# A change to a kernel

A Trainium2 kernel in raw Bass. Each change is traced through the code before it is run; then its result is given, and at the end why.

## The inputs

The reference program's inputs, by name, type and shape:

~~~text
x: float32 [64, 32, 256]
ctx_1024: float32 [64, 257, 256]
L0_xattn_Wq: float32 [256, 256]
L0_xattn_bq: float32 [256]
L0_xattn_Aq: float32 [8, 256]
L0_xattn_Bq: float32 [256, 8]
L0_xattn_Wk: float32 [256, 256]
L0_xattn_bk: float32 [256]
L0_xattn_Ak: float32 [8, 256]
L0_xattn_Bk: float32 [256, 8]
L0_xattn_Wv: float32 [256, 256]
L0_xattn_bv: float32 [256]
L0_xattn_Av: float32 [8, 256]
L0_xattn_Bv: float32 [256, 8]
L0_xattn_Wo: float32 [256, 256]
L0_xattn_bo: float32 [256]
L0_xattn_Ao: float32 [8, 256]
L0_xattn_Bo: float32 [256, 8]
L0_attn_ln1_g: float32 [256]
L0_attn_ln1_b: float32 [256]
L0_attn_ln2_g: float32 [256]
L0_attn_ln2_b: float32 [256]
L0_attn_tm_mu_k: float32 [256]
L0_attn_tm_mu_v: float32 [256]
L0_attn_tm_mu_r: float32 [256]
L0_attn_time_decay: float32 [256]
L0_attn_time_first: float32 [256]
L0_attn_Wk: float32 [256, 256]
L0_attn_Wv: float32 [256, 256]
L0_attn_Wr: float32 [256, 256]
L0_attn_Wo: float32 [256, 256]
L0_attn_router_w: float32 [256, 8]
L0_attn_cm_mu_k: float32 [8, 256]
L0_attn_cm_mu_r: float32 [8, 256]
L0_attn_eWk: float32 [8, 256, 512]
L0_attn_eWv: float32 [8, 512, 256]
L0_attn_eWr: float32 [8, 256, 256]
L0_ffn_w1s: float32 [256, 1024]
L0_ffn_w2s: float32 [256, 1024]
L0_ffn_w3s: float32 [1024, 256]
L0_ffn_W1: float32 [8, 256, 1024]
L0_ffn_W2: float32 [8, 256, 1024]
L0_ffn_W3: float32 [8, 1024, 256]
L0_ffn_Wg: float32 [256, 8]
~~~

## The kernel

This version passes the check below. Parts that the changes do not touch are left out, as marked.

~~~python
from contextlib import ExitStack
import concourse.bass as bass
from concourse import mybir
P = 128
F32 = mybir.dt.float32
BF16 = mybir.dt.bfloat16
I32 = mybir.dt.int32
U32 = mybir.dt.uint32
ALU = mybir.AluOpType
ACT = mybir.ActivationFunctionType
AX = mybir.AxisListType.X
EPS = 1e-5
# ... lines 13 to 15 left out
class Step:
    def __init__(self, trip, offset, ring):
        self.trip, self.offset, self.ring = trip, offset, ring
        self.n = trip * ring + offset
        self.slot = offset % ring
        self.lap = trip + offset // ring
    def back(self, k, count):
        s = Step(self.trip, self.offset - k, self.ring)
        return s if not isinstance(s.n, int) or 0 <= s.n < count else None
# ... lines 25 to 33 left out
def need(eng, sem, value):
    if not isinstance(value, int) or value > 0:
        eng.wait_ge(sem, value)
class Order:
    def __init__(self, eng, sem, per, step=0):
        self.eng, self.sem, self.per, self.step, self.k = eng, sem, per, step, 0
    def then(self, ins):
        ins.then_inc(self.sem, 1)
        self.k += 1
    def settle(self):
        self.eng.drain()
# ... lines 45 to 49 left out
def perceiver_block(nc, x_in, ctx_in, Wq, bq, Aq, Bq, Wk, bk, Ak, Bk, Wv, bv, Av, Bv, Wo, bo, Ao, Bo,
                    ln1_g, ln1_b, ln2_g, ln2_b, mu_k, mu_v, mu_r, decay, first, tWk, tWv, tWr, tWo,
                    router_w, cm_mu_k, cm_mu_r, eWk, eWv, eWr, w1s, w2s, w3s, W1, W2, W3, Wg, out):
    BATCH, S, D = x_in.shape
    T = ctx_in.shape[1]
    KD = D // P
    G = BATCH * S // P
# ... lines 57 to 72 left out
    with cx, nc.allow_non_contiguous_dma(reason="per-channel vectors, one element a partition"):
        def sb(name, shape, dt=F32, where=cx):
            return where.enter_context(nc.sbuf_tensor(name, shape, dt))
        def sem(name):
            return cx.enter_context(nc.semaphore(name))
# ... lines 78 to 85 left out
        a_x2 = sb("a_x2", [P, G, D])
# ... lines 87 to 95 left out
        ws12 = a_x2[:].rearrange("p c d -> p (c d)").rearrange("p (i k h) -> p i k h", i=2, k=KD)
# ... lines 97 to 102 left out
        picked = sem("picked")
        def wait_picked(pool, before, s):
            if isinstance(s.n, int):
                pool.wait_ge(picked, before + s.n + 1)
            else:
                pool.drain()
# ... lines 109 to 117 left out
        g2 = sb("g2", [P, D])
        b2 = sb("b2", [P, D])
# ... lines 120 to 125 left out
        ld_y, ld_yc, wneg_done, zero_out = (sem(n) for n in ("ld_y", "ld_yc", "wneg_done", "zero_out"))
        xs = ExitStack()
        with xs:
# ... lines 129 to 170 left out
            ld_x, ld_w, ld_l, ld_lora = (sem(n) for n in ("ld_x", "ld_w", "ld_l", "ld_lora"))
            ld_ctx = [sem(f"ld_ctx{i}") for i in range(N3)]
            const_ord = sem("const_ord")
            pe_set, dv_set, pe_wt, ac_wt = (sem(n) for n in ("pe_set", "dv_set", "pe_wt", "ac_wt"))
            pe_t0, pe_t1, pe_q, pe_v, pe_s, pe_pt, pe_o, pe_w = (sem(n) for n in (
                "pe_t0", "pe_t1", "pe_q", "pe_v", "pe_s", "pe_pt", "pe_o", "pe_w"))
            dv_t0, dv_v, dv_o, dv_w, dv_ln0, dv_ln1, dv_max = (sem(n) for n in (
                "dv_t0", "dv_v", "dv_o", "dv_w", "dv_ln0", "dv_ln1", "dv_max"))
            ac_t1, ac_q, ac_exp, ac_pt, ac_o = (sem(n) for n in ("ac_t1", "ac_q", "ac_exp", "ac_pt", "ac_o"))
            po_r0, po_r1, po_xb, po_last = (sem(n) for n in ("po_r0", "po_r1", "po_xb", "po_last"))
            CONSTS = 8
            STEPS = G + 3
            with nc.Block() as block:
                @block.sync
                def _(sp):
# ... lines 186 to 204 left out
                    sp.dma_start(g2[:], row(ln2_g)).then_inc(ld_y, 16)
                    sp.dma_start(b2[:], row(ln2_b)).then_inc(ld_y, 16)
# ... lines 207 to 216 left out
                def _(pool):
# ... lines 218 to 237 left out
                    def time_mix_constants(part):
                        if part == 0:
                            pool.wait_ge(ld_y, 16 * 7)
                            pool.wait_ge(ld_yc, 16 * 7)
                            nc.gpsimd.tensor_scalar(one_mu[:], mu[:], -1.0, 1.0, ALU.mult, ALU.add)
# ... lines 243 to 245 left out
                            for j in range(BG):
                                pool.drain()
# ... lines 248 to 250 left out
                            for k in range(KD):
                                nc.gpsimd.tensor_scalar(w_pad[:, k], w_pad[:, k], wneg[:, k:k + 1], None, ALU.add)
                            pool.drain()
                            nc.gpsimd.memset(w_pad[:, :, :, 0:1], NEG)
                        else:
                            i = part - 1
                            for k in range(KD):
                                for h, m in enumerate((mu, one_mu)):
                                    nc.gpsimd.tensor_scalar(mixed_w[:, i, k, h], mixed_w[:, i, k, 1], m[:, i, k:k + 1],
                                                            None, ALU.mult)
# ... lines 261 to 266 left out
                    def body(s):
                        a, d = s.back(0, G), s.back(3, G)
                        if a and s.back(-1, G):
                            rstd0(s.back(-1, G))
# ... lines 271 to 279 left out
                        if a:
                            pool.wait_ge(dv_ln0, s.n * 4 + 4)
                            nc.gpsimd.tensor_tensor(xz[:, s.n], xz[:, s.n], bo_b[:], ALU.add).then_inc(po_xb, 1)
# ... lines 283 to 287 left out
                def _(pe):
# ... lines 289 to 319 left out
                    def context_T(s, j):
                        if j == 0:
                            pe.wait_ge(ld_ctx[s.slot], s.lap * 16 + 16)
# ... lines 323 to 393 left out
                    def body(s):
                        a, b, c = s.back(0, G), s.back(1, G), s.back(2, G)
# ... lines 396 to 411 left out
                        if a and s.back(-1, G):
                            hidden_T(s.back(-1, G))
# ... lines 414 to 418 left out
                def _(act):
# ... lines 420 to 431 left out
                    def body(s):
                        a, b, c = s.back(0, G), s.back(1, G), s.back(2, G)
# ... lines 434 to 456 left out
                        if isinstance(s.n, int) and s.n == 0:
                            act.wait_ge(ld_yc, 16 * 7)
                            nc.scalar.activation(wneg[:], wd[:], ACT.Exp)
                            act.drain()
# ... lines 461 to 463 left out
                def _(dve):
                    dve.wait_ge(pe_set, 8)
                    for i in range(2):
                        nc.vector.tensor_scalar(lora_bT[:, 2 * i:2 * i + 2].rearrange("r i k p -> r (i k p)"),
                                                banks[i][0:R, :], LORA_SCALE, None, ALU.mult).then_inc(dv_set, 1)
                    dve.wait_ge(pe_set, 10)
                    nc.vector.tensor_copy(last_T[:].rearrange("p k b -> p (k b)"), banks[2][:, 0:KD * BATCH]).then_inc(dv_set, 1)
                    for i in range(4):
                        dve.wait_ge(pe_set, 10 + KD * (i + 1))
                        w = w_T[:, i].rearrange("p k o -> p (k o)")
                        nc.vector.tensor_tensor(w, banks[3 + i][:], w, ALU.add).then_inc(dv_set, 1)
                    def norm_stats(o, src, st, mv, var):
# ... lines 476 to 478 left out
                        o.then(nc.vector.tensor_scalar(var, mv[:, 1:2], EPS, None, ALU.add))
                    def norm_apply(o, dst, src, mv, rstd):
                        o.then(nc.vector.tensor_scalar(dst, src, mv[:, 0:1], rstd, ALU.subtract, ALU.mult))
# ... lines 482 to 496 left out
                    def body(s):
                        a, b, c, d = (s.back(k, G) for k in range(4))
                        n0 = ln0(s.back(-1, G)) if a and s.back(-1, G) else None
# ... lines 500 to 510 left out
                        if d:
                            dve.wait_ge(po_r1, d.n * 2 + 1)
                            norm_apply(n1, a_x2[:, d.n], x1[:, d.n], mv1[:, 0, d.slot], rs1[:, 0, d.slot])
                            norm_stats(n1, a_x2[:, d.n], st1[:, 1, d.slot], mv1[:, 1, d.slot], var1[:, 1, d.slot])
                        if a:
                            dve.wait_ge(pe_v, a.n + 1)
                            need(dve, pe_o, a.n - N3 + 1)
                            nc.vector.tensor_tensor(v_own[:, a.slot], bV[:, 0:D], bv_b[:], ALU.add).then_inc(dv_v, 1)
                            copy_T0(a, 2, kT[:, a.slot, 3], 512)
                        if c:
                            dve.wait_ge(pe_w, c.n * 2 + 2)
                            dve.wait_ge(po_xb, c.n + 1)
                            nc.vector.tensor_tensor(x1[:, c.n], bW[:, 0:D], xz[:, c.n], ALU.add).then_inc(dv_w, 1)
                        if d:
                            dve.wait_ge(po_r1, d.n * 2 + 2)
                            norm_apply(n1, xz[:, d.n], a_x2[:, d.n], mv1[:, 1, d.slot], rs1[:, 1, d.slot])
                            n1.close()
                        if b:
# ... lines 529 to 533 left out
                            o.then(nc.vector.tensor_scalar(o_nat[:, b.slot], bO[:, 0:D], srec[:, b.slot], None, ALU.mult))
                        if n0:
                            copy_hidden(s.back(-1, G))
                        if a:
# ... lines 538 to 540 left out
                            o.then(nc.vector.tensor_scalar(snm[:, a.slot], smx[:, a.slot], -float(D) ** -0.5, None, ALU.mult))
# ... lines 542 to 553 left out
        cm_mu = sb("cm_mu", [P, 2, E, KD], where=moe)
        logits = sb("logits", [P, G, E], where=moe)
        ld_moe = [sem(f"ld_moe{i}") for i in range(4)]
        ei_out = [sem(f"ei_out{i}") for i in range(2)]
        ys = ExitStack()
        with ys:
            def yb(name, shape, dt=F32):
                return sb(name, shape, dt, ys)
            NY = 2
            def pad(name):
                return yb(name, [P, NY, KD, BG, SP1])
            def flat(name):
                return yb(name, [P, NY, KD * P])
            z_in = yb("z_in", [P, NY, D])
            xn, kp, vp, pp, e1b, e2b, evb, aa, bb = (pad(n) for n in (
                "xn", "kp", "vp", "pp", "e1b", "e2b", "evb", "aa", "bb"))
            d1, d2, qq, d3, d4, e1, e2, e2v, e1a, e1bb, er, r_lim, rw = (flat(n) for n in (
                "d1", "d2", "qq", "d3", "d4", "e1", "e2", "e2v", "e1a", "e1bb", "er", "r_lim", "rw"))
            z3 = yb("z3", [P, NY, D])
            ei = yb("ei", [P, NY, D])
            ei_shift = yb("ei_shift", [P, NY, D])
            eiT = yb("eiT", [P, NY, KD, P])
            st3 = yb("st3", [P, NY, 6])
            mv3 = yb("mv3", [P, NY, 2])
            var3 = yb("var3", [P, NY, 1])
            rs3 = yb("rs3", [P, NY, 1])
            bZ, bKV, bR, bX, bE, bL = banks[0:6]
            y_pad = sem("y_pad")
# ... lines 582 to 593 stand in the diff
            def body_of(t, s):
                return t[:, s.slot, :, :, 1:SP1].rearrange("p k j s -> p (k j) s")
            def before(t, s):
                return t[:, s.slot, :, :, 0:S].rearrange("p k j s -> p (k j) s")
            def line(t, s):
                return t[:, s.slot].rearrange("p k j s -> p (k j s)")
            def seqs(t, s):
                return t[:, s.slot].rearrange("p (q s) -> p q s", s=S)
            with nc.Block() as block:
                @block.sync
                def _(sp):
                    sp.dma_start(ewk_sb[:], eWk.rearrange("e (k p) f -> p e k f", p=P)).then_inc(ld_moe[0], 16)
                    sp.dma_start(ewr_sb[:], eWr.rearrange("e (k p) f -> p e k f", p=P)).then_inc(ld_moe[1], 16)
                    sp.dma_start(ewv_sb[:], eWv.rearrange("e (k p) f -> p e k f", p=P)).then_inc(ld_moe[2], 16)
                    sp.dma_start(rows_e[0:1, 0:D], zero_row[:]).then_inc(zero_out, 16)
                    for i, m in enumerate((cm_mu_k, cm_mu_r)):
                        for e in range(E):
                            sp.dma_start(cm_mu[:, i, e], m[e].rearrange("(k p) -> p k", p=P)).then_inc(ld_moe[3], 16)
# ... lines 612 to 618 stand in the diff
                    sweep(sp, YSTEPS, YPEEL, NY, body, YTAIL)
                    sp.wait_ge(zero_out, 16)
                    for i in range(NY):
                        sp.wait_ge(ei_out[i], 32 * G // NY)
                @block.gpsimd
                def _(pool):
                    for t in (xn, e1b, evb, e2b, vp):
                        nc.gpsimd.memset(t[:, :, :, :, 0:1], 0.0)
                    nc.gpsimd.memset(kp[:, :, :, :, 0:1], NEG).then_inc(y_pad, 1)
                    def iota(t, pattern, channel):
                        nc.gpsimd.iota(t, pattern, base=0, channel_multiplier=channel,
                                       allow_small_or_imprecise_dtypes=True).then_inc(rt_consts, 1)
                    iota(iota_e[:], [[1, E]], 0)
                    iota(iota_bf[:], [[1, P]], 0)
                    iota(tile_bf[:], [[1, NT1]], 0)
                    iota(tile_lo[:], [[P, G]], 0)
                    iota(iota_t[:], [[1, NT1]], 0)
                    iota(chunk_id[:], [[1, G]], 0)
                    iota(part_id[:], [[0, 1]], 1)
                    nc.gpsimd.memset(ones_e[:], 1.0).then_inc(rt_consts, 1)
                    nc.gpsimd.memset(before_m[:], 1.0).then_inc(rt_consts, 1)
                    nc.gpsimd.memset(ones_m[:], 1.0).then_inc(rt_consts, 1)
                    nc.gpsimd.memset(chunk_on[:], 1.0)
                    pool.drain()
                    nc.gpsimd.memset(chunk_on[:, :, 0:1], 0.0).then_inc(rt_consts, 1)
# ... lines 644 to 650 stand in the diff
                            nc.gpsimd.tensor_tensor(seqs(d2, w), body_of(kp, w), body_of(pp, w), ALU.subtract).then_inc(po_d2, 1)
                        if v:
# ... lines 653 to 670 stand in the diff
                            pool.wait_ge(ac_e2b, w.n + 1)
                            need(pool, dv_scan, w.n - NY + 1)
                            nc.gpsimd.tensor_tensor(body_of(evb, w), body_of(e2b, w), body_of(vp, w), ALU.mult).then_inc(po_ev, 1)
                            pool.wait_ge(ac_e2, w.n + 1)
                            need(pool, dv_rw, w.n - NY + 1)
# ... lines 676 to 682 stand in the diff
                def _(pe):
                    def products(s, i):
                        for m in range(KD):
                            o = (bKV, bKV, bR)[i][:, (i % 2 * KD + m) * P:(i % 2 * KD + m + 1) * P]
                            for k in range(KD):
                                for h in range(2):
                                    last = nc.tensor.matmul(o.rearrange("p (j s) -> p j s", j=BG),
                                                            mixed_w[:, i, k, h, m * P:(m + 1) * P],
                                                            xn[:, s.slot, k, :, 1 - h:1 - h + S],
                                                            start=k == 0 and h == 0, stop=k == KD - 1 and h == 1)
                        return last
                    def body(s):
                        a, b, x, g = s.back(0, G), s.back(1, G), s.back(4, G), s.back(6, G)
                        if b:
                            pe.wait_ge(ac_z, b.n + 1)
                            need(pe, ac_kv, b.n)
                            products(b, 0)
                            products(b, 1).then_inc(pe_kv, 1)
                        if a:
                            pe.wait_ge(ac_zin, a.n + 1)
                            need(pe, ac_z, a.n)
                            for k in range(KD):
# ... lines 705 to 711 stand in the diff
                            last.then_inc(pe_e, 1)
                        if b:
                            need(pe, dv_r, b.n)
                            products(b, 2).then_inc(pe_r, 1)
                        if g:
                            pe.wait_ge(ac_ei, g.n + 1)
                            need(pe, dv_lg, g.n)
                            for k in range(KD):
                                last = nc.tensor.matmul(bL[:, 0:E], eiT[:, g.slot, k], r_w[:, k], start=k == 0, stop=k == KD - 1)
                            last.then_inc(pe_l, 1)
                        if x:
                            pe.wait_ge(dv_rw, x.n + 1)
                            need(pe, dv_x2, x.n)
                            for k in range(KD):
                                last = nc.tensor.matmul(bX[:, 0:D], rw[:, x.slot, k * P:(k + 1) * P], t_wo[:, k],
                                                        start=k == 0, stop=k == KD - 1)
                            last.then_inc(pe_x, 1)
                    sweep(pe, YSTEPS, YPEEL, NY, body, YTAIL)
                @block.scalar
                def _(act):
                    act.wait_ge(y_pad, 1)
                    def copy_in(s):
                        need(act, pe_z, s.n - NY + 1)
                        nc.scalar.activation(z_in[:, s.slot], xz[:, s.n], ACT.Copy).then_inc(ac_zin, 1)
                    def body(s):
                        a, b, w, d, g = (s.back(k, G) for k in (0, 1, 2, 5, 6))
                        if b:
                            act.wait_ge(pe_kv, b.n + 1)
                            need(act, po_e2v, b.n - NY + 1)
                            need(act, dv_qq, b.n - NY + 1)
# ... lines 742 to 751 left out
                            last.then_inc(ac_z, 1)
                        if g:
                            act.wait_ge(pe_e, g.n + 1)
                            need(act, pe_l, g.n - NY + 1)
                            nc.scalar.activation(eiT[:, g.slot].rearrange("p k t -> p (k t)"), bE[:, 0:KD * P],
                                                 ACT.Copy).then_inc(ac_ei, 1)
                        if w:
                            act.wait_ge(dv_r, w.n + 1)
                            need(act, dv_rw, w.n - NY + 1)
                            nc.scalar.activation(er[:, w.slot], r_lim[:, w.slot], ACT.Exp, scale=-1.0).then_inc(ac_r, 1)
                            need(act, dv_scan, w.n - NY + 1)
                            need(act, po_ev, w.n - NY + 1)
                            act.wait_ge(dv_d1, w.n + 1)
                            for k in range(KD):
                                last = nc.scalar.activation(e1b[:, w.slot, k, :, 1:SP1],
                                                            d1[:, w.slot, k * P:(k + 1) * P].rearrange("p (j s) -> p j s", s=S),
                                                            ACT.Exp, bias=wneg[:, k:k + 1])
                            last.then_inc(ac_e1b, 1)
                            act.wait_ge(po_d2, w.n + 1)
                            nc.scalar.activation(body_of(e2b, w), seqs(d2, w), ACT.Exp).then_inc(ac_e2b, 1)
                            act.wait_ge(dv_d3, w.n + 1)
                            need(act, po_num, w.n - NY + 1)
                            nc.scalar.activation(e1[:, w.slot], d3[:, w.slot], ACT.Exp).then_inc(ac_e1, 1)
                            act.wait_ge(po_d4, w.n + 1)
                            need(act, po_e2v, w.n - NY + 1)
                            for k in range(KD):
                                last = nc.scalar.activation(e2[:, w.slot, k * P:(k + 1) * P], d4[:, w.slot, k * P:(k + 1) * P],
                                                            ACT.Exp, bias=u_c[:, k:k + 1])
                            last.then_inc(ac_e2, 1)
# ... lines 781 to 787 stand in the diff
                    sweep(act, YSTEPS, YPEEL, NY, body, YTAIL)
                @block.vector
                def _(dve):
                    dve.wait_ge(y_pad, 1)
                    def body(s):
                        b, w, v, x, d, g = (s.back(k, G) for k in range(1, 7))
                        if w:
                            dve.wait_ge(ac_kv, w.n + 1)
                            need(dve, po_d4, w.n - NY + 1)
                            nc.vector.tensor_tensor_scan(line(pp, w), w_pad[:].rearrange("p k j s -> p (k j s)"),
                                                         line(kp, w), NEG, ALU.add, ALU.max).then_inc(dv_pp, 1)
                        if v:
                            dve.wait_ge(ac_e1b, v.n + 1)
                            dve.wait_ge(ac_e2b, v.n + 1)
                            need(dve, po_num, v.n - NY + 1)
                            nc.vector.tensor_tensor_scan(line(bb, v), line(e1b, v), line(e2b, v), 0.0, ALU.mult, ALU.add)
# ... lines 804 to 816 stand in the diff
                                last = nc.vector.scalar_tensor_tensor(
                                    qq[:, w.slot, k * P:(k + 1) * P].rearrange("p (j s) -> p j s", s=S),
                                    kp[:, w.slot, k, :, 1:SP1], u_c[:, k:k + 1], pp[:, w.slot, k, :, 0:S], ALU.add, ALU.max)
                            last.then_inc(dv_qq, 1)
                            dve.drain()
# ... lines 822 to 831 stand in the diff
                            nc.vector.reciprocal(e1bb[:, v.slot], e1bb[:, v.slot])
                        if b:
                            dve.wait_ge(pe_r, b.n + 1)
                            need(dve, ac_r, b.n - NY + 1)
                            nc.vector.tensor_scalar(r_lim[:, b.slot], bR[:, 0:KD * P], -R_LOW, None, ALU.max).then_inc(dv_r, 1)
                        if x:
                            dve.wait_ge(pe_x, x.n + 1)
                            nc.vector.tensor_tensor(a_x2[:, x.n], bX[:, 0:D], a_x2[:, x.n], ALU.add).then_inc(dv_x2, 1)
                        if v or x:
                            dve.drain()
                        if v:
                            dve.wait_ge(po_num, v.n + 1)
                            need(dve, pe_x, v.n - NY + 1)
                            nc.vector.tensor_tensor(rw[:, v.slot], e1a[:, v.slot], e1bb[:, v.slot], ALU.mult).then_inc(dv_rw, 1)
                        if x:
                            nc.vector.bn_stats(st3[:, x.slot], a_x2[:, x.n])
                        if g:
                            dve.wait_ge(pe_l, g.n + 1)
                            nc.vector.tensor_copy(logits[:, g.n], bL[:, 0:E]).then_inc(dv_lg, 1)
                        if x:
                            dve.drain()
                            nc.vector.bn_aggr(mv3[:, x.slot], st3[:, x.slot])
# ... lines 854 to 859 stand in the diff
                def rb(name, shape, dt=F32):
                    return sb(tag + name, shape, dt, rs)
                tile_id = iota_t[:, 0:tiles]
                mx, total = rb("mx", [P, G]), rb("total", [P, G])
                pr = rb("pr", [P, G, E])
                top, at = rb("top", [P, G, 8]), rb("at", [P, G, 8], U32)
                at_f = rb("at_f", [P, choices, G])
                hot = rb("hot", [P, choices, G, E])
                mask = rb("mask", [P, G, E], BF16)
                tot_ec, run_ec, pos = rb("tot_ec", [P, E, G]), rb("run_ec", [P, E, G]), rb("pos", [P, G, E])
                cmp_eg = rb("cmp_eg", [P, E, G])
                n_tiles, t_end, base = rb("n_tiles", [P, E]), rb("t_end", [P, E]), rb("base", [P, E])
                cmp_te = rb("cmp_te", [P, tiles, E])
                te_f = rb("te_f", [P, tiles])
                prod = rb("prod", [P, choices, G, E])
                slot_f, slot_i = rb("slot_f", [P, choices, G]), rb("slot_i", [P, choices, G], I32)
                q_i, r_i = rb("q_i", [P, choices, G], I32), rb("r_i", [P, choices, G], I32)
                q_f, r_f = rb("q_f", [P, choices, G], BF16), rb("r_f", [P, choices, G], BF16)
                hot_r = rb("hot_r", [P, choices, G, P], BF16)
                hot_q = rb("hot_q", [P, choices, G, tiles], BF16)
                hot_cp = rb("hot_cp", [P, choices, G, 2, tiles], BF16)
                table_p = rb("table_p", [P, tiles])
                bC, bTab = banks[0], banks[7]
                s_mask, s_cnt, s_hot, s_tab = (sem(tag + n) for n in ("mask", "cnt", "hot", "tab"))
                if softmax:
                    s_sub, s_exp = sem(tag + "sub"), sem(tag + "exp")
                with nc.Block() as block:
                    if pool_work:
# ... lines 888 to 915 left out
                    def _(dve):
                        def step(ins):
                            dve.drain()
# ... lines 919 to 927 left out
                        if softmax:
                            step(nc.vector.reduce_max(mx[:], scores_in[:], AX))
                            nc.vector.tensor_tensor(pr[:], scores_in[:], over_e(mx[:]), ALU.subtract).then_inc(s_sub, 1)
# ... lines 931 to 933 left out
                            tt(pr[:], pr[:], over_e(total[:]), ALU.mult)
# ... lines 935 to 937 left out
                        dve.drain()
                        for c in range(G):
                            nc.vector.max_index(at[:, c], top[:, c], src[:, c])
                        dve.drain()
                        if weights is not None:
                            tt(total[:], top[:, :, 0], top[:, :, 1], ALU.add)
                            step(nc.vector.reciprocal(total[:], total[:]))
                            for k in range(choices):
                                nc.vector.tensor_tensor(weights[:, k], top[:, :, k], total[:], ALU.mult)
# ... lines 947 to 950 left out
                        if choices == 2:
                            nc.vector.tensor_tensor(mask[:], hot[:, 0], hot[:, 1], ALU.add).then_inc(s_mask, 1)
# ... lines 953 to 956 left out
                        step(nc.vector.tensor_tensor_scan(run_ec[:].rearrange("p e c -> p (e c)"),
                                                          chunk_on[:].rearrange("p e c -> p (e c)"),
                                                          tot_ec[:].rearrange("p e c -> p (e c)"), 0.0, ALU.mult, ALU.add))
                        tt(cmp_eg[:], over_g(run_ec[:, :, G - 1]), tile_lo[:].unsqueeze(1).to_broadcast([P, E, G]), ALU.is_gt)
                        step(nc.vector.reduce_sum(n_tiles[:], cmp_eg[:], AX))
                        step(nc.vector.tensor_tensor_scan(t_end[:], ones_e[:], n_tiles[:], 0.0, ALU.mult, ALU.add))
                        tt(base[:], t_end[:], n_tiles[:], ALU.subtract)
                        step(nc.vector.tensor_scalar(base[:], base[:], float(P), None, ALU.mult))
                        tt(run_ec[:], run_ec[:], tot_ec[:], ALU.subtract)
                        tt(run_ec[:], run_ec[:], over_g(base[:]), ALU.add)
                        tt(pos[:], bC[:, 0:G * E].rearrange("p (c e) -> p c e", e=E),
                           run_ec[:].rearrange("p e c -> p c e"), ALU.add)
                        tt(cmp_te[:], t_end[:].unsqueeze(1).to_broadcast([P, tiles, E]),
                           tile_id.unsqueeze(2).to_broadcast([P, tiles, E]), ALU.is_le)
                        for k in range(choices):
                            nc.vector.tensor_tensor(prod[:, k], hot[:, k], pos[:], ALU.mult)
# ... lines 973 to 987 left out
                        dve.drain()
                        for k in range(choices):
                            nc.vector.tensor_tensor(hot_r[:, k], iota_bf[:].unsqueeze(1).to_broadcast([P, G, P]),
                                                    r_f[:, k].unsqueeze(2).to_broadcast([P, G, P]), ALU.is_equal)
                            nc.vector.tensor_tensor(hot_cp[:, k, :, 0], hot_q[:, k],
                                                    chunk_id[:].unsqueeze(2).to_broadcast([P, G, tiles]), ALU.mult)
                            nc.vector.tensor_scalar(hot_cp[:, k, :, 1], hot_q[:, k], part_id[:], None,
                                                    ALU.mult).then_inc(s_hot, 1)
                        dve.wait_ge(s_tab, 1)
                        step(nc.vector.tensor_copy(table_p[:], bTab[:, tiles:2 * tiles]))
                        nc.vector.scalar_tensor_tensor(table[:], bTab[:, 0:tiles], float(P), table_p[:], ALU.mult, ALU.add)
# ... lines 999 to 1002 left out
        def add_x2():
            for c in range(0, G, 4):
                nc.gpsimd.tensor_tensor(x1[:, c:c + 4], x1[:, c:c + 4], a_x2[:, c:c + 4], ALU.add)
        routing("r1_", 2, NT1, logits, True, table1, expert1, slot1, gate, add_x2)
        ws3 = mixed_w[:].rearrange("p i k h d -> p (i k h d)")[:, 0:HC * D].rearrange("p (f d) -> p f d", d=D)
        ld_s = sem("ld_s")
        rows_y = nc.dram_tensor("rows_y", [NT1 * P, D], F32).ap()
        with ExitStack() as ms:
# ... lines 1011 to 1024 left out
            (pe_a, pe_r, pe_h, pe_y, ac_p, ac_sig, ac_relu, dv_d, dv_x, dv_sq, dv_y, po_mu, ac_wk) = (
                sem("m_" + n) for n in ("pe_a pe_r pe_h pe_y ac_p ac_sig ac_relu dv_d dv_x dv_sq dv_y "
                                        "po_mu ac_wk").split())
            got = [sem(f"m_got{i}") for i in range(NM)]
            put = [sem(f"m_put{i}") for i in range(NM)]
            MSTEPS = NT1 + 2
            with nc.Block() as block:
# ... lines 1032 to 1046 left out
                def _(pe):
                    for i in range(3):
                        pe.wait_ge(ld_moe[i], 16)
                    def body(s):
                        a, b, d = (s.back(k, NT1) for k in range(3))
                        if a:
                            pe.wait_ge(got[a.slot], a.lap * 16 + 16)
# ... lines 1054 to 1080 left out
                def _(act):
                    act.wait_ge(ld_moe[0], 16)
                    def body(s):
                        a, b = s.back(0, NT1), s.back(1, NT1)
# ... lines 1085 to 1101 left out
                def _(dve):
                    def body(s):
                        a, b, d = (s.back(k, NT1) for k in range(3))
                        if a:
                            dve.wait_ge(ac_p, a.n + 1)
                            nc.vector.tensor_tensor(diffT[:, a.slot].rearrange("p k t -> p (k t)"), bA[:, KD * P:],
                                                    prevT[:, a.slot].rearrange("p k t -> p (k t)"), ALU.subtract).then_inc(dv_d, 1)
                            dve.drain()
                            dve.wait_ge(po_mu, a.n + 1)
                            need(dve, pe_r, a.n - NM + 1)
                            for i, o in enumerate((xk, xr)):
                                for k in range(KD):
                                    last = nc.vector.scalar_tensor_tensor(o[:, a.slot, k], diffT[:, a.slot, k],
                                                                          mu_e[:, a.slot, i, k:k + 1], prevT[:, a.slot, k],
                                                                          ALU.mult, ALU.add)
                            last.then_inc(dv_x, 1)
                        if b:
                            dve.wait_ge(ac_relu, b.n + 1)
                            need(dve, pe_y, b.n - NM + 1)
                            nc.vector.tensor_tensor(hT[:, b.slot].rearrange("p f t -> p (f t)"), bH[:], h_relu[:, b.slot], ALU.mult).then_inc(dv_sq, 1)
                        if d:
                            dve.wait_ge(pe_y, d.n + 1)
                            dve.wait_ge(ac_sig, d.n + 1)
                            need(dve, put[d.slot], d.lap * 16)
                            nc.vector.tensor_tensor(y[:, d.slot], bY[:, 0:D], sig[:, d.slot], ALU.mult).then_inc(dv_y, 1)
# ... lines 1127 to 1155 left out
        c_got = [sem(f"c_got{i}") for i in range(KEPT)]
        class Geglu:
            def __init__(self, tag):
                self.pe_u, self.pe_g, self.pe_y, self.ac_g, self.dv_h, self.dv_y = (
                    sem(tag + n) for n in ("pe_u", "pe_g", "pe_y", "ac_g", "dv_h", "dv_y"))
# ... lines 1161 to 1176 left out
            def products(self, dve, u, parity):
                for half in range(2):
# ... lines 1179 to 1182 left out
                    nc.vector.tensor_tensor(hT[:, parity, half * HH:(half + 1) * HH].rearrange("p f t -> p (f t)"),
                                            bG[half][:], act_g[:, half], ALU.mult).then_inc(self.dv_h, 1)
# ... lines 1185 to 1190 left out
            def add_shared(self, dve, u, parity, chunk):
                dve.wait_ge(self.pe_y, u + 1)
                nc.vector.tensor_tensor(xz[:, chunk], bY[parity][:, 0:D], xz[:, chunk], ALU.add).then_inc(self.dv_y, 1)
        with ExitStack() as cs:
# ... lines 1195 to 1201 left out
            pe_z, pe_l, ac_z, dv_x, dv_var, dv_z, dv_l, po_r = (sem("c_" + n) for n in (
                "pe_z pe_l ac_z dv_x dv_var dv_z dv_l po_r").split())
            ge = Geglu("c_")
            got = c_got
            put = [sem(f"c_put{i}") for i in range(NC)]
            CSTEPS, CPEEL, CTAIL = G + 2, 5, 5
            with nc.Block() as block:
# ... lines 1209 to 1217 left out
                def _(pool):
                    def body(s):
                        a, b = s.back(0, G), s.back(1, G)
# ... lines 1221 to 1228 left out
                        if b:
                            pool.wait_ge(dv_var, b.n + 1)
# ... lines 1231 to 1233 left out
                def _(pe):
                    pe.wait_ge(ld_s, 16 * 4)
                    def body(s):
                        a, u, v = s.back(0, G), s.back(1, SHARED_C), s.back(2, SHARED_C)
# ... lines 1238 to 1255 left out
                def _(act):
                    def body(s):
                        a, u = s.back(0, G), s.back(1, SHARED_C)
# ... lines 1259 to 1268 left out
                def _(dve):
                    def body(s):
                        a, b, u, v = s.back(0, G), s.back(1, G), s.back(1, SHARED_C), s.back(3, SHARED_C)
                        if a:
                            dve.wait_ge(got[a.slot], a.lap * 32 + 32)
                            nc.vector.scalar_tensor_tensor(xz[:, a.n], ya[:, a.slot], gate[:, 0, bass.ds(a.n, 1)],
                                                           x1[:, a.n], ALU.mult, ALU.add)
                            dve.drain()
                            nc.vector.scalar_tensor_tensor(xz[:, a.n], yb2[:, a.slot], gate[:, 1, bass.ds(a.n, 1)],
                                                           xz[:, a.n], ALU.mult, ALU.add).then_inc(dv_x, 1)
                            dve.drain()
                            nc.vector.bn_stats(st4[:, a.slot], xz[:, a.n])
                            dve.drain()
                            nc.vector.bn_aggr(mv4[:, a.slot], st4[:, a.slot])
                            dve.drain()
                            need(dve, po_r, a.n - NC + 1)
                            nc.vector.tensor_scalar(var4[:, a.slot], mv4[:, a.slot, 1:2], EPS, None, ALU.add).then_inc(dv_var, 1)
                        if v:
                            ge.add_shared(dve, v.n, v.slot % 2, v.n)
                        if a:
                            dve.wait_ge(po_r, a.n + 1)
                            need(dve, pe_z, a.n - NC + 1)
                            need(dve, put[a.slot], a.lap * 16)
                            nc.vector.tensor_scalar(z4[:, a.slot], xz[:, a.n], mv4[:, a.slot, 0:1], rs4[:, a.slot],
                                                    ALU.subtract, ALU.mult).then_inc(dv_z, 1)
                        if u:
                            ge.products(dve, u.n, u.slot % 2)
                        if b:
                            dve.wait_ge(pe_l, b.n + 1)
                            nc.vector.tensor_copy(logits2[:, b.n], bL[:, 0:E]).then_inc(dv_l, 1)
                    sweep(dve, CSTEPS, CPEEL, NC, body, CTAIL)
        ge = Geglu("f_")
# ... lines 1301 to 1307 stand in the diff
            def fb(name, shape, dt=F32):
                return sb(name, shape, dt, fs)
            we12 = fb("we12", [P, NF, 2, KD, H])
            we3 = fb("we3", [P, NF, HC, D])
            pick = fb("pick_f", [P, NZ, 1], U32)
            zr = fb("zr", [P, NZ, D])
            zT = fb("zT_f", [P, NF, KD, P])
            yr = fb("yr", [P, NF, D])
            yg = x1
            pe_z, ac_z, e_sum, e_out = (sem("f_" + n) for n in "pe_z ac_z e_sum e_out".split())
            got_w12 = [sem(f"f_got_w12{i}") for i in range(NF)]
            got_w3 = [sem(f"f_got_w3{i}") for i in range(NF)]
            got_g = [sem(f"f_got_g{i}") for i in range(NG)]
            put = [sem(f"f_put{i}") for i in range(NF)]
            FIRST = G - KEPT
            LAST = FIRST + 2
            FPEEL, FTAIL = 5, 2
            def unit_r(s):
                return s.n + 2, s.offset % 2
            def weights_of(s):
                return s.slot % NF, s.lap * (NZ // NF) + s.slot // NF
            def unit_s(chunk):
                u = chunk - FIRST + (0 if chunk < LAST else NT2)
                return u, u % 2
            with nc.Block() as block:
                @block.sync
                def _(sp):
                    def load_w12(s):
                        e = sp.value_load(expert2[0:1, bass.ds(s.n, 1)], min_val=0, max_val=E - 1)
                        p = s.back(NF, NT2)
# ... lines 1338 to 1342 left out
                    def load_w3(s):
                        e = sp.value_load(expert2[0:1, bass.ds(s.n, 1)], min_val=0, max_val=E - 1)
                        p = s.back(NF, NT2)
# ... lines 1346 to 1349 left out
                    def body(s):
                        load_w12(s)
                        if s.back(1, NT2):
                            load_w3(s.back(1, NT2))
# ... lines 1354 to 1360 left out
                def _(pool):
# ... lines 1362 to 1371 left out
                    for c in range(G):
                        need(pool, e_sum, c - NG + 1)
                        nc.gpsimd.indirect_dma_start(out=yg[:, c], out_offset=None, in_=rows_f[:, :],
                                                     in_offset=bass.IndirectOffsetOnAxis(ap=slot2[:, 0, c:c + 1], axis=0)
                                                     ).then_inc(got_g[c % NG], 16)
                @block.tensor
                def _(pe):
                    def transpose_z(s):
                        need(pe, ac_z, s.n)
                        pe.wait_ge(got_r[s.slot], s.lap * 16 + GOT0 + 16)
# ... lines 1382 to 1384 left out
                    def down_routed(s):
                        w, lap = weights_of(s)
                        pe.wait_ge(got_w3[w], lap * 16 + 16)
                        ge.down(pe, *unit_r(s), we3[:, w])
                    def body(s):
                        before, after = s.back(1, NT2), s.back(-1, NT2)
                        pe.wait_ge(ac_z, s.n + 1)
                        w, lap = weights_of(s)
                        pe.wait_ge(got_w12[w], lap * 32 + 32)
# ... lines 1394 to 1396 left out
                        if before:
                            down_routed(before)
# ... lines 1399 to 1410 left out
                def _(act):
                    def copy_z(s):
                        act.wait_ge(pe_z, s.n + 1)
                        p = s.back(NF, NT2)
# ... lines 1415 to 1421 left out
                    def body(s):
                        ge.gelus(act, unit_r(s)[0])
                        if s.back(-1, NT2):
                            copy_z(s.back(-1, NT2))
                        if s.back(1, NT2):
                            store(s.back(1, NT2))
# ... lines 1428 to 1435 left out
                def _(dve):
# ... lines 1437 to 1441 left out
                    def body(s):
                        ge.products(dve, *unit_r(s))
                        if s.back(1, NT2):
                            take_routed(s.back(1, NT2))
                    def finish(chunks):
                        dve.drain()
                        for c in chunks:
                            dve.wait_ge(got_g[c % NG], (c // NG + 1) * 16)
                            nc.vector.tensor_tensor(xz[:, c], xz[:, c], yg[:, c], ALU.add).then_inc(e_sum, 1)
# ... lines 1451 to 1482 left out
~~~

## The check

Each version is built for the chip and then run in the instruction-level simulator with its race detector on. The run must end, and the outputs must be finite and agree with the reference within bounds. A version can fail by a data race, a semaphore race, a deadlock, NaN or inf, wrong values, a read of memory that it has not written, or a refusal by the build. The simulator fills memory that was never written with NaN and refuses most reads of bytes that still belong to an earlier tile.

## Change 1, to the kernel above

~~~diff
--- before.py
+++ after.py
@@ -582,12 +582,12 @@
             rt_consts = sem("rt_consts")
             (pe_z, pe_kv, pe_r, pe_x, pe_e, pe_l,
              ac_zin, ac_z, ac_kv, ac_r, ac_e1b, ac_e2b, ac_e1, ac_e2, ac_ei, ac_sh,
-             dv_pp, dv_d1, dv_qq, dv_d3, dv_scan, dv_rw, dv_r, dv_x2, dv_var, dv_z3, dv_lg,
-             po_d2, po_d4, po_ev, po_e2v, po_e1b, po_num, po_r3, po_ei) = (sem("y_" + n) for n in (
+             dv_pp, dv_d1, dv_qq, dv_d3, dv_scan, dv_rw, dv_r, dv_x2, dv_var, dv_ei, dv_lg,
+             po_d2, po_d4, po_ev, po_e2v, po_den, po_num, po_r3) = (sem("y_" + n) for n in (
                  "pe_z pe_kv pe_r pe_x pe_e pe_l "
                  "ac_zin ac_z ac_kv ac_r ac_e1b ac_e2b ac_e1 ac_e2 ac_ei ac_sh "
-                 "dv_pp dv_d1 dv_qq dv_d3 dv_scan dv_rw dv_r dv_x2 dv_var dv_z3 dv_lg "
-                 "po_d2 po_d4 po_ev po_e2v po_e1b po_num po_r3 po_ei").split())
+                 "dv_pp dv_d1 dv_qq dv_d3 dv_scan dv_rw dv_r dv_x2 dv_var dv_ei dv_lg "
+                 "po_d2 po_d4 po_ev po_e2v po_den po_num po_r3").split())
             YSTEPS = G + 6
             YPEEL = 8
             YTAIL = 7
@@ -612,7 +612,7 @@
                     def body(s):
                         d = s.back(5, G)
                         if d:
-                            sp.wait_ge(po_ei, d.n + 1)
+                            sp.wait_ge(dv_ei, d.n + 1)
                             sp.dma_start(rows_e[bass.ds(d.n * P, P), D:2 * D], ei[:, d.slot]).then_inc(ei_out[d.slot], 16)
                             sp.wait_ge(ac_sh, d.n + 1)
                             sp.dma_start(rows_e[bass.ds(d.n * P + 1, P), 0:D], ei_shift[:, d.slot]).then_inc(ei_out[d.slot], 16)
@@ -644,7 +644,7 @@
                     nc.gpsimd.affine_select(out=before_m[:], in_=before_m[:], compare_op=ALU.is_gt, fill=0.0, base=0,
                                             pattern=[[1, P]], channel_multiplier=-1).then_inc(rt_consts, 2)
                     def body(s):
-                        w, v, x, d = s.back(2, G), s.back(3, G), s.back(4, G), s.back(5, G)
+                        w, v, x = s.back(2, G), s.back(3, G), s.back(4, G)
                         if w:
                             need(pool, ac_e2, w.n - NY + 1)
                             pool.wait_ge(dv_pp, w.n + 1)
@@ -653,18 +653,12 @@
                             pool.wait_ge(dv_scan, v.n + 1)
                             pool.wait_ge(ac_e1, v.n + 1)
                             need(pool, dv_rw, v.n - NY + 1)
-                            nc.gpsimd.tensor_tensor(seqs(e1bb, v), seqs(e1, v), before(bb, v), ALU.mult).then_inc(po_e1b, 1)
+                            nc.gpsimd.tensor_tensor(seqs(e1bb, v), seqs(e1, v), before(bb, v), ALU.mult)
                             nc.gpsimd.tensor_tensor(seqs(e1a, v), seqs(e1, v), before(aa, v), ALU.mult)
                             pool.drain()
+                            pool.wait_ge(ac_e2, v.n + 1)
+                            nc.gpsimd.tensor_tensor(e1bb[:, v.slot], e1bb[:, v.slot], e2[:, v.slot], ALU.add).then_inc(po_den, 1)
                             nc.gpsimd.tensor_tensor(e1a[:, v.slot], e1a[:, v.slot], e2v[:, v.slot], ALU.add).then_inc(po_num, 1)
-                        if d:
-                            pool.wait_ge(dv_z3, d.n + 1)
-                            need(pool, pe_e, d.n - NY + 1)
-                            need(pool, ac_sh, d.n - NY + 1)
-                            need(pool, ei_out[d.slot], d.lap * 32)
-                            nc.gpsimd.tensor_tensor(ei[:, d.slot], z3[:, d.slot], g2[:], ALU.mult)
-                            pool.drain()
-                            nc.gpsimd.tensor_tensor(ei[:, d.slot], ei[:, d.slot], b2[:], ALU.add).then_inc(po_ei, 1)
                         if w:
                             pool.wait_ge(dv_qq, w.n + 1)
                             nc.gpsimd.tensor_tensor(seqs(d4, w), body_of(kp, w), seqs(qq, w), ALU.subtract).then_inc(po_d4, 1)
@@ -676,7 +670,7 @@
                             nc.gpsimd.tensor_tensor(seqs(e2v, w), seqs(e2, w), body_of(vp, w), ALU.mult).then_inc(po_e2v, 1)
                         if x:
                             pool.wait_ge(dv_var, x.n + 1)
-                            need(pool, dv_z3, x.n - NY + 1)
+                            need(pool, dv_ei, x.n - NY + 1)
                             nc.gpsimd.tensor_tensor(rs3[:, x.slot], var3[:, x.slot], eps_pow[:], ALU.pow).then_inc(po_r3, 1)
                     sweep(pool, YSTEPS, YPEEL, NY, body, YTAIL)
                 @block.tensor
@@ -705,7 +699,7 @@
                                 last = nc.tensor.transpose(bZ[:, k * P:(k + 1) * P], z_in[:, a.slot, k * P:(k + 1) * P], ident[:])
                             last.then_inc(pe_z, 1)
                         if g:
-                            pe.wait_ge(po_ei, g.n + 1)
+                            pe.wait_ge(dv_ei, g.n + 1)
                             need(pe, ac_ei, g.n)
                             for k in range(KD):
                                 last = nc.tensor.transpose(bE[:, k * P:(k + 1) * P], ei[:, g.slot, k * P:(k + 1) * P], ident[:])
@@ -781,7 +775,7 @@
                         if s.back(-1, G):
                             copy_in(s.back(-1, G))
                         if d:
-                            act.wait_ge(po_ei, d.n + 1)
+                            act.wait_ge(dv_ei, d.n + 1)
                             need(act, ei_out[d.slot], d.lap * 32)
                             nc.scalar.activation(ei_shift[:, d.slot], ei[:, d.slot], ACT.Copy, scale=keep[:]).then_inc(ac_sh, 1)
                     copy_in(Step(0, 0, NY))
@@ -804,13 +798,16 @@
                             dve.wait_ge(po_ev, v.n + 1)
                             nc.vector.tensor_tensor_scan(line(aa, v), line(e1b, v), line(evb, v), 0.0, ALU.mult,
                                                          ALU.add).then_inc(dv_scan, 1)
+                        if d or w:
+                            dve.drain()
                         if d:
                             dve.wait_ge(po_r3, d.n + 1)
-                            need(dve, po_ei, d.n - NY + 1)
-                            nc.vector.tensor_scalar(z3[:, d.slot], a_x2[:, d.n], mv3[:, d.slot, 0:1], rs3[:, d.slot],
-                                                    ALU.subtract, ALU.mult).then_inc(dv_z3, 1)
+                            need(dve, pe_e, d.n - NY + 1)
+                            need(dve, ac_sh, d.n - NY + 1)
+                            need(dve, ei_out[d.slot], d.lap * 32)
+                            nc.vector.scalar_tensor_tensor(ei[:, d.slot], z3[:, d.slot], rs3[:, d.slot], b2[:],
+                                                           ALU.mult, ALU.add).then_inc(dv_ei, 1)
                         if w:
-                            dve.drain()
                             need(dve, ac_e1b, w.n - NY + 1)
                             nc.vector.tensor_tensor(seqs(d1, w), before(pp, w), body_of(pp, w), ALU.subtract).then_inc(dv_d1, 1)
                             for k in range(KD):
@@ -822,10 +819,7 @@
                             need(dve, ac_e1, w.n - NY + 1)
                             nc.vector.tensor_tensor(seqs(d3, w), before(pp, w), seqs(qq, w), ALU.subtract).then_inc(dv_d3, 1)
                         if v:
-                            dve.wait_ge(po_e1b, v.n + 1)
-                            dve.wait_ge(ac_e2, v.n + 1)
-                            nc.vector.tensor_tensor(e1bb[:, v.slot], e1bb[:, v.slot], e2[:, v.slot], ALU.add)
-                            dve.drain()
+                            dve.wait_ge(po_den, v.n + 1)
                             dve.wait_ge(ac_r, v.n + 1)
                             nc.vector.scalar_tensor_tensor(e1bb[:, v.slot], er[:, v.slot], 1.0, e1bb[:, v.slot], ALU.add, ALU.mult)
                             dve.drain()
@@ -854,6 +848,8 @@
                             dve.drain()
                             need(dve, po_r3, x.n - NY + 1)
                             nc.vector.tensor_scalar(var3[:, x.slot], mv3[:, x.slot, 1:2], EPS, None, ALU.add).then_inc(dv_var, 1)
+                            nc.vector.scalar_tensor_tensor(z3[:, x.slot], a_x2[:, x.n], mv3[:, x.slot, 0:1], g2[:],
+                                                           ALU.subtract, ALU.mult)
                     sweep(dve, YSTEPS, YPEEL, NY, body, YTAIL)
         def routing(tag, choices, tiles, scores_in, softmax, table, tile_expert, slot_of, weights, pool_work=None, unit=None):
             with ExitStack() as rs:
@@ -1301,7 +1297,7 @@
         routing("r2_", 1, NT2, logits2, False, table2, expert2, slot2, None, None, ge)
         with ExitStack() as fs:
             NF = 2
-            NG = 4
+            NG = 5
             NZ = 4
             got_r, GOT0 = c_got, G // KEPT * 32
             assert NZ == KEPT and NZ % NF == 0
~~~

### Trace

1. Hunks in order.
- Names: `dv_z3`, `po_e1b`, `po_ei` go; `dv_ei`, `po_den` come.
- SP: the store of `ei` waits `dv_ei`.
- Pool `body`: `d` is dropped. The `e1bb` product loses its increment. `e1bb += e2` moves here with `wait_ge(ac_e2, v.n + 1)` and increments `po_den`. The `ei` block goes.
- Pool `rs3`: its reuse guard becomes `dv_ei`.
- PE transposes and ACT `ei_shift`: they wait `dv_ei`.
- DVE: the drain moves before the `d` block under `if d or w`, and `ei = z3*rs3 + b2` is written there with the three reuse guards.
- DVE `v`: the add and one drain go, and `po_den` is awaited.
- DVE `x`: after `var3`, `z3 = (a_x2 - mean)*g2` is added.
- Last section: `NG` goes 4 to 5, touching `got_g` and the `e_sum` guard.

2. Semaphore names and count. The old DVE and Pool lists hold 11 and 8 names; the new ones hold 11 and 7. The strings match the tuple in order: `dv_var dv_ei dv_lg`, `po_e2v po_den po_num po_r3`. All come from `sem`, held in `cx`, so none is freed early. The `y_` block gives one back and `got_g` takes one more. The Trainium skill's overview gives 256 semaphores per core; the total is unchanged, so the limit cannot be newly crossed.

3. Pool denominator. For tile n at step n+3, Pool waits `dv_scan`, `ac_e1` and `dv_rw >= n-1`, multiplies into `e1bb` and `e1a`, drains, waits `ac_e2 >= n+1`, then adds. Is `e2` of tile n available? ACT writes it in step n+2 after `po_d4 >= n+1`, which Pool issues in its step n+2. Pool itself already met `pool.wait_ge(ac_e2, w.n + 1)` at the end of step n+2. The new wait is therefore already satisfied and adds no cycle. The in-place read of `e1bb` follows `pool.drain()`, as does the read of `e2v` from the step before.

4. Can ACT overwrite `e2` too early? Tile n+2 uses the same slot. In the same `w` block ACT has passed `need(act, dv_rw, w.n - NY + 1)`, value n+1. DVE increments `dv_rw` for tile n only after `wait_ge(po_den, v.n + 1)`, hence after Pool's add read `e2`. ACT also waits `po_num >= n+1` before overwriting `e1`; both products that read it lie before the drain ahead of that increment. The removed `po_e1b` has no other printed reader.

5. `e1bb` on DVE. `po_den >= n+1` follows the add's completion. DVE then runs `(er + 1)*e1bb`, drain, reciprocal, `if v or x: dve.drain()`, and `rw`. Pool's next write of the slot needs `dv_rw >= n+1`. Handover is complete in both directions. The removed drain served only the removed DVE add.

6. `z3`. Tile n is written at DVE step n+4 as the last instruction of the body, without an increment. Its inputs: `mv3` was aggregated before the `dve.drain()` that precedes `var3`; `a_x2[:, n]` was written before the `if v or x` drain. Its reader is DVE at step n+5, where `d` is tile n. The Trainium skill's VectorE page warns that the per-instruction pipeline flush does not make a same-engine read after write safe. Does an explicit drain lie between? At step n+5 `if d or w: dve.drain()` comes first, and it runs even in the tail where `w` is None. For the last tile G-1, write at step G+3, read at G+4, below `YSTEPS = G + 6`; `w` is None there and `d` alone triggers the drain. The read is covered.

7. `z3` reuse: tile n+2 writes the slot at step n+6, after the read at n+5 and after the drains of step n+6. `mv3` of tile n is no longer read at n+5, so its next write at n+6 is less constrained than before. `rs3`: written by Pool at step n+4, read after `po_r3 >= n+1`; its overwrite for n+2 waits `dv_ei >= n+1`.

8. `g2` and `b2` now have a DVE reader. SP loads them on `ld_y`; Pool waits `16 * 7` in the earlier block. The rest of the SP list is left out, though that same wait served Pool's former reads. Is DVE ordered after Pool's wait? DVE reads `w_pad`, written by Pool in that earlier block, with only `y_pad` at its head, and `y_pad` is incremented by Pool in the new block, after everything in Pool's earlier stream. `dve.wait_ge(y_pad, 1)` therefore itself carries Pool's `ld_y` wait to DVE. Closed by that line.

9. `ei` guards. Tile n at step n+5 waits `pe_e >= n-1`, `ac_sh >= n-1`, `ei_out[slot] >= lap*32`. For n = 0, 1 all are skipped. For n = 2: slot 0, lap 1, values 1, 1, 32; tile 0 issued exactly two DMAs of 16 on `ei_out[0]`, so 32 is full completion. For n = 7: slot 1, lap 3, 96 covers tiles 1, 3, 5. Nothing of tile n is issued before `dv_ei >= n+1`, so no partial counts mix. All four consumers (SP, ACT, PE, Pool's guard) use `dv_ei`.

10. Can these waits on DVE close a cycle? At DVE step t, tile t-5. `pe_e >= t-6` is tile t-7, PE step t-1. That needs ACT step t-2 (`ac_zin`, `ac_z`, `ac_kv`), whose `w` tile t-4 needs `dv_d1`, `dv_d3` of DVE step t-2 and `po_d4` of Pool step t-2. PE step t-2 needs `dv_rw` of tile t-6, DVE step t-3. `ac_sh` tile t-7 is ACT step t-2, fed by `dv_ei` of DVE step t-2. The stores are SP step t-2. `po_r3` of tile t-5 is Pool step t-1, whose `ac_e2` of tile t-3 depends on ACT step t-1, PE step t-1 and DVE step t-1. Nothing reaches into DVE step t.

11. Pool step t: `v` needs `dv_scan` of DVE step t, issued before the `d` block, and gives `po_den` before its own wait for `dv_qq`; DVE issues `qq` before waiting `po_den`. No circle.

12. Operands and arithmetic: `scalar_tensor_tensor(out, in0, scalar, in1, op0, op1)`, as in the `gate` lines. `(x - mean)*g2`, then `*rstd + b2`, equals the old `((x - mean)*rstd)*g2 + b2` up to rounding. All are [P, D] SBUF tensors with [P, 1] scalars, fp32, starting on partition 0, so VectorE's quadrant hang condition is not met.

13. `NG = 5`. Gather c waits `e_sum >= c-4`; `finish` waits `got_g[c % 5] >= (c // 5 + 1)*16`. For c = 5: `e_sum >= 1`, chunk 0 consumed, so slot 0's first 16 was met before the second begins. For c = 9: `e_sum >= 5`, chunks 0 to 4 consumed, slot 4 target 32. This presumes ascending chunks; the calls of `finish` are left out. The destination `yg[:, c]` is separate per chunk, so no storage ring depends on `NG`. The guard is looser by one, so no new deadlock. Any further use of `NG` is not printed.

14. Weighing. No fault was met. The riskiest access is the DVE read of `z3` across a step boundary without a semaphore; `if d or w: dve.drain()` closes it. Next is the `e2` reuse, closed through `po_den` and `dv_rw`. The residual doubt is in the unprinted `finish` calls. The forecast is a pass.

Verdict before the run: it passes the check (chance of passing: 91 in 100).

### Result

The version passed the check.

## Why change 1 passed

A near version failed with a data race:

~~~text
RaceCondition: Single-core race (core 0)
READ(z3) without proper synchronization with prior op WRITE(z3) which is DVE instruction #377, but this READ is only synchronized with DVE instructions through #376.
Prior Instruction I-3708 : DVE TensorScalarPtr out=[dt.float32@z3_set:[[512, 128], [1, 256]]] in=[dt.float32@a_x2_set:[[4096, 128], [1, 256]], dt.float32@mv3_set:[[4, 128], [1, 1]], dt.float32@g2_set:[[256, 128], [1, 256]]] op0=AluOpType.subtract reverse0=False op1=AluOpType.mult reverse1=False apply_transpose=False is_tensor_scalar_addr=False is_scalar_tensor_tensor=True is_tensor_tensor_scan=False negate_second_output=False 
[cut]
~~~

From that version to this one:

~~~diff
--- before.py
+++ after.py
@@ -799,4 +799,6 @@
                             nc.vector.tensor_tensor_scan(line(aa, v), line(e1b, v), line(evb, v), 0.0, ALU.mult,
                                                          ALU.add).then_inc(dv_scan, 1)
+                        if d or w:
+                            dve.drain()
                         if d:
                             dve.wait_ge(po_r3, d.n + 1)
@@ -807,5 +809,4 @@
                                                            ALU.mult, ALU.add).then_inc(dv_ei, 1)
                         if w:
-                            dve.drain()
                             need(dve, ac_e1b, w.n - NY + 1)
                             nc.vector.tensor_tensor(seqs(d1, w), before(pp, w), body_of(pp, w), ALU.subtract).then_inc(dv_d1, 1)
~~~

The weakest point is `z3`, which DVE now both writes and reads with no semaphore. The write ends the `x` block of one step. The read, `z3[:, d.slot], rs3[:, d.slot], b2[:]`, comes in the `d` block of the next step. `if d or w: dve.drain()` stands between them, also in the tail where `w` is None.

The near version had this drain inside `if w:`, after the `d` block, so no drain lay between the write and the read. Its message reports a READ of `z3` against DVE #377, whose operands (`a_x2`, `mv3`, `g2`) are those of the new write, with synchronization reaching only #376. #376 is likely the `var3` instruction just before it: that one increments `dv_var`, Pool waits for it, and `po_r3` brings that order back to DVE. The `z3` write follows it and increments nothing, so `wait_ge(po_r3, d.n + 1)` cannot cover it. The moved drain does.

The deciding rule comes from the message: the checker wants an explicit order between two DVE instructions. The Trainium skill's VectorE page agrees that the built-in flush does not make a same-engine read after write safe. It also says that one intervening DVE op removed the staleness in its measured cases. What the near version would do on a chip is not shown here.

The old `z3` read was on Pool behind `dv_z3`. The `d1` reads of `pp` keep their drain, since it still precedes the `w` block.

The trace in hindsight. The forecast was right. Step 6 decided it: it asked for an explicit drain between the `z3` write at step n+4 and the read at n+5 and found it, tail included. Step 8 rests partly on left-out lines: the call of `time_mix_constants(0)` and the full list of loads on `ld_y`. Step 13 presumes ascending chunks in the unprinted `finish` calls, and says so. The pass settles both doubts for the simulator: no race on `g2` or `b2`, and no hang or race with `NG = 5`. The trace did not remark that `po_r3` orders DVE only through the `var3` instruction, which is likely why the drain is needed even though a wait stands right before the read.

To carry over. When a reader is moved onto the engine that writes the buffer and the handover semaphore is dropped, look for an explicit drain between write and read on every path, tail steps included. A wait that comes back through another engine covers only the instructions up to the one that signalled it.
